# A change to a kernel

A Trainium2 kernel in raw Bass. Each change is traced through the code before it is run; then its result is given, and at the end why.

## The inputs

The reference program's inputs, by name, type and shape:

~~~text
L0_attn_x: float32 [1, 2048, 128]
L0_attn_W_in_o: float32 [128, 512]
L0_attn_b_in_o: float32 [512]
L0_attn_W_out_o: float32 [256, 128]
L0_attn_b_out_o: float32 [128]
L0_attn_W_in_i: float32 [256, 512]
L0_attn_conv_w: float32 [256, 4]
L0_attn_conv_b: float32 [256]
L0_attn_W_xp: float32 [256, 160]
L0_attn_W_dt: float32 [128, 256]
L0_attn_b_dt: float32 [256]
L0_attn_A_log: float32 [256, 16]
L0_attn_D_skip: float32 [256]
L0_attn_W_out_i: float32 [256, 256]
L0_ffn_ln1_w: float32 [128]
L0_ffn_ln1_b: float32 [128]
L0_ffn_q_w: float32 [128, 128]
L0_ffn_q_b: float32 [128]
L0_ffn_k_w: float32 [128, 128]
L0_ffn_k_b: float32 [128]
L0_ffn_v_w: float32 [128, 128]
L0_ffn_v_b: float32 [128]
L0_ffn_o_w: float32 [128, 128]
L0_ffn_o_b: float32 [128]
L0_ffn_ln2_w: float32 [128]
L0_ffn_ln2_b: float32 [128]
L0_ffn_router_w: float32 [128, 16]
L0_ffn_fc1_w: float32 [16, 128, 512]
L0_ffn_fc1_b: float32 [16, 512]
L0_ffn_fc2_w: float32 [16, 512, 128]
L0_ffn_fc2_b: float32 [16, 128]
L1_attn_Wq: float32 [128, 128]
L1_attn_Wk: float32 [128, 128]
L1_attn_Wv: float32 [128, 128]
L1_attn_Wo: float32 [128, 128]
L1_ffn_router_w: float32 [8, 128]
L1_ffn_experts_bias: float32 [8]
L1_ffn_w1: float32 [8, 128, 256]
L1_ffn_w3: float32 [8, 128, 256]
L1_ffn_w2: float32 [8, 256, 128]
L1_ffn_sw1: float32 [1, 128, 256]
L1_ffn_sw3: float32 [1, 128, 256]
L1_ffn_sw2: float32 [1, 256, 128]
~~~

## The kernel

This version passes the check below. Parts that the changes do not touch are left out, as marked.

~~~python
from contextlib import ExitStack
import concourse.bass as bass
from concourse import mybir
ALU = mybir.AluOpType
ACT = mybir.ActivationFunctionType
AX = mybir.AxisListType
F32 = mybir.dt.float32
BF16 = mybir.dt.bfloat16
I32 = mybir.dt.int32
P = 128
T = 2048
D = 128
NT = T // P
CW = 512
NC = T // CW
# ... lines 16 to 18 left out
HALF = T // 2
EPS = 1e-5
NEG = -3.0e38
NH = 16
HD = D // NH
SCORE_SCALE = HD ** -0.5
ROWS = 9 * HD
# ... lines 26 to 28 left out
def ds(i, n):
    return bass.ds(i * n, n)
def program(nc, a, out):
    with ExitStack() as ctx:
        ctx.enter_context(nc.allow_non_contiguous_dma(reason="small per-channel vectors"))
        def sb(name, shape, dt=F32):
            return ctx.enter_context(nc.sbuf_tensor(name, shape, dt))
        def sem(name):
            return ctx.enter_context(nc.semaphore(name))
        arena = sb("arena", [P, 18, T])
        extra = sb("extra", [P, 4112])
        psum_a = ctx.enter_context(nc.psum_tensor("psum_a", [P, T], F32))
        psum_b = ctx.enter_context(nc.psum_tensor("psum_b", [P, T], F32))
        psum_ab = [psum_a, psum_b]
        def slot(i):
            return arena[:, i, :]
        def pair(i):
            return arena[:, i:i + 2, :]
        def tiled(ap):
            return ap.rearrange("p (t d) -> p t d", d=D)
        ident = sb("ident", [P, P])
        ident_bf = sb("ident_bf", [P, P], BF16)
# ... lines 51 to 60 stand in the diff
        w_dt = sb("w_dt", [P, DI])
        w_out_i = sb("w_out_i", [P, NM, DI])
        w_out_o = sb("w_out_o", [P, NM, D])
# ... lines 64 to 75 left out
        carry = sb("carry", [P, NM, NS])
        x_loaded = sem("x_loaded")
        mamba_weights_loaded = sem("mamba_weights_loaded")
# ... lines 79 to 85 stand in the diff
        NORMS = ["ln_a", "ln_b", "ln_b1", "ln_b2", "ln_c", "ln_d"]
        tile_stats, tile_aggr, var_ready, std_ready, rstd_ready, tile_normed = (
# ... lines 88 to 96 left out
        def read_turned(e, xT, filled, read):
            for c in range(NC):
                e.wait_ge(filled, c + 1)
                e.activation(xT[:, c * CW:(c + 1) * CW], psum_a[:, c * CW:(c + 1) * CW], ACT.Copy).then_inc(read, 1)
# ... lines 101 to 182 left out
        def mamba_loads(e):
            e.dma_start(tiled(x_tok), a["L0_attn_x"].rearrange("b (t p) d -> p (b t) d", p=P)).then_inc(x_loaded, 16)
# ... lines 185 to 201 left out
        MAMBA_LOADS = 13
        def row_of(v):
# ... lines 204 to 233 stand in the diff
            e.wait_ge(mamba_weights_loaded, 16 * MAMBA_LOADS)
            e.wait_ge(tile_normed, normed("ln_a"))
            e.tensor_tensor(tiled(x_tok), tiled(x_tok), b_out_row.unsqueeze(1).to_broadcast([P, NT, D]), ALU.add).then_inc(x_scaled, 1)
            def state(step, first=False):
# ... lines 238 to 241 left out
                e.tensor_tensor(hc[:, 0, :], hs[:, 0, :], c_copy, ALU.mult).then_inc(hc0_done, 1)
# ... lines 243 to 245 left out
        def mamba_pe(e):
            e.wait_ge(consts_ready, CONSTS)
# ... lines 248 to 331 left out
        def mamba_act(e):
# ... lines 333 to 335 left out
            def read(n, dst, func, bias=None, m=P):
# ... lines 337 to 388 left out
        def mamba_dve(e):
# ... lines 390 to 423 left out
            for h in range(2):
# ... lines 425 to 429 left out
                def state(n, b, first=False, last=False):
# ... lines 431 to 435 left out
                    for m in range(NM):
                        e.wait_ge(dA_ready, 2 * step + m + 1)
                        start = 0.0 if h == 0 else carry[:, m, bass.ds(n, 1)]
                        e.tensor_tensor_scan(hs[:, m, :], dA[b][:, m, :], dBu[b][:, m, :], start, ALU.mult, ALU.add).then_inc(scan_done, 1)
# ... lines 440 to 447 left out
                    e.tensor_tensor(hc[:, 1, :], hs[:, 1, :], psum_a[:, HALF:T], ALU.mult).then_inc(hc1_done, 1)
# ... lines 449 to 461 left out
                e.tensor_tensor(gate_in[:, :, cols], hs, gate_in[:, :, cols], ALU.mult).then_inc(yg_ready, 1)
                e.wait_ge(yg_ready, h + 1)
            for m in range(NM):
                e.wait_ge(piece_filled, 14 + m)
                e.tensor_tensor(out_i[:, m, :], psum_ab[(13 + m) % 2][:, :], gate_out[m], ALU.mult).then_inc(piece_freed, 1)
            e.wait_ge(piece_filled, 16)
            e.wait_ge(x_scaled, 1)
# ... lines 469 to 544 stand in the diff
            s = Attention()
            s.xT_filled = sem(f"att{L}_xT_filled")
            s.xT_read = sem(f"att{L}_xT_read")
            s.qkv_filled = sem(f"att{L}_qkv_filled")
            s.qkv_read = sem(f"att{L}_qkv_read")
            s.qk_split = sem(f"att{L}_qk_split")
            s.parts_stored = sem(f"att{L}_parts_stored")
            s.ring_filled = sem(f"att{L}_ring_filled")
            s.ring_freed = sem(f"att{L}_ring_freed")
            s.scores_filled = sem(f"att{L}_scores_filled")
            s.exp_done = sem(f"att{L}_exp_done")
            s.context_done = sem(f"att{L}_context_done")
            s.context_read = sem(f"att{L}_context_read")
# ... lines 558 to 570 stand in the diff
            s.m_loaded = [sem(f"att{L}_m_loaded{b}") for b in range(2)]
            s.e_loaded = [sem(f"att{L}_e_loaded{b}") for b in range(2)]
            s.maxrow_loaded = [sem(f"att{L}_maxrow_loaded{b}") for b in range(2)]
# ... lines 574 to 577 left out
            s.q_parts = arena[:, 4:6, :].rearrange("p a n -> p (a n)").bitcast(BF16).rearrange("p (i n) -> p i n", i=4)
            s.k_parts = arena[:, 6:8, :].rearrange("p a n -> p (a n)").bitcast(BF16).rearrange("p (i n) -> p i n", i=4)
            s.full, s.rest = [slot(8), slot(16)], slot(9)
# ... lines 581 to 603 stand in the diff
            e.wait_ge(s.qk_split, 1)
            for i in range(3):
                e.dma_start(s.q_dram[:, i, :, :],
                            s.q_parts[:, i, :]).then_inc(s.parts_stored, 16)
            e.wait_ge(s.qk_split, 2)
# ... lines 609 to 615 stand in the diff
                                s.q_dram[bass.ds(h, 1), :, :, :].rearrange("a i d t -> (a i d) t")).then_inc(done, 16)
                    e.dma_start(k[24 * r:24 * r + 24, b, :],
                                s.k_dram[bass.ds(h, 1), r:r + 3, :, :].rearrange("a i d t -> (a i d) t")).then_inc(done, 16)
            def maxrow(h, b):
                e.wait_ge(s.maxrow_turned, h + 1)
                e.dma_start(s.m_dram[b, :, :], s.mrow[:, b, :]).then_inc(s.maxrow_stored, 16)
# ... lines 622 to 628 stand in the diff
                    load(s.mq, s.mk, h + 3, 1 - b, s.m_loaded[1 - b])
            load(s.mq, s.mk, 0, 0, s.m_loaded[0])
# ... lines 631 to 636 left out
                step(2 * i + 1, 1)
            for h in range(NH - 4, NH - 1):
# ... lines 639 to 661 stand in the diff
                for i in range(4):
                    t = e.transpose(psum_b[:, i * P:(i + 1) * P], s.wt_raw[:, i, :], ident[:, :])
                t.then_inc(s.weights_turned, 1)
                e.wait_ge(s.weights_read, 1)
# ... lines 666 to 673 left out
            for t in range(NT):
                i = e.matmul(psum_b[:, t * P:(t + 1) * P], s.xT[:, t * P:(t + 1) * P], s.w[:, 2, :], start=True, stop=True)
# ... lines 676 to 744 stand in the diff
                if (kind, k, ahead) == ("max", 0, 2):
                    e.wait_ge(s.m_loaded[1], 96)
                ring_wait(AHEAD + n)
# ... lines 748 to 761 stand in the diff
            e.wait_ge(s.ctx_read, 1)
            for t in range(NT):
                i = e.matmul(psum_b[:, t * P:(t + 1) * P], s.ctxT[:, t * P:(t + 1) * P], s.w[:, 3, :], start=True, stop=True)
            i.then_inc(s.out_filled, 1)
        def att_act(e, s):
            if s.wt_raw is not None:
                e.wait_ge(s.weights_turned, 1)
                e.activation(s.w[:, :, :].rearrange("p a n -> p (a n)"), psum_b[:, 0:4 * P], ACT.Copy).then_inc(s.weights_read, 1)
            read_turned(e, s.xT, s.xT_filled, s.xT_read)
            for n, (scale, bias) in enumerate(((SCORE_SCALE, q_b_scaled), (1.0, k_b))):
                e.wait_ge(s.qkv_filled, n + 1)
                if s.L == 0:
                    e.activation(s.full[n], psum_ab[1 - n][:, :], ACT.Identity, scale=scale, bias=bias).then_inc(s.qkv_read, 1)
                else:
                    e.activation(s.full[n], psum_ab[1 - n][:, :], ACT.Copy, scale=scale).then_inc(s.qkv_read, 1)
            if s.L == 1:
# ... lines 778 to 807 stand in the diff
            for n, parts in enumerate((s.q_parts, s.k_parts)):
                e.wait_ge(s.qkv_read, n + 1)
                dve_link(e, e.tensor_copy(parts[:, 0, :], s.full[n]))
# ... lines 811 to 814 left out
            if s.L == 0:
                e.wait_ge(s.qkv_filled, 3)
                e.tensor_tensor(tiled(s.v), tiled(psum_b[:, :]), v_b_row.unsqueeze(1).to_broadcast([P, NT, D]), ALU.add).then_inc(s.qkv_read, 1)
            e.wait_ge(s.qkv_read, 3)
            dve_link(e, e.memset(s.mpart, NEG))
            dve_link(e, e.memset(s.mparts, 0.0))
            e.sem_inc(s.ring_freed, AHEAD)
# ... lines 822 to 871 stand in the diff
        hidden2 = slot(2)
        att0 = attention(0, slot(2), "ln_b1", w_att[0], None)
# ... lines 874 to 893 left out
        def att0_before_pool(e):
            e.wait_ge(attention_weights_loaded, 16 * ATT_LOADS)
            e.wait_ge(tile_normed, normed("ln_b1"))
            e.tensor_tensor(tiled(hidden), tiled(hidden), wide(o_b_row), ALU.add).then_inc(h_biased, 1)
# ... lines 898 to 926 left out
        got = [slot(9), slot(10)]
# ... lines 928 to 939 left out
        before = cut(2560, 512).rearrange("p (t s e) -> p t s e", s=2, e=E0)
        largest, second, index, total, = (cut(3072 + 16 * i, 16) for i in range(4))
# ... lines 942 to 1020 left out
        def moe0_pe(e):
# ... lines 1022 to 1033 left out
            def up(x, pair, b, first=False):
                ps = psum_ab[b]
# ... lines 1036 to 1044 left out
            def down(x, b):
                ps = psum_ab[b]
# ... lines 1047 to 1075 left out
        def moe0_dve(e):
# ... lines 1077 to 1122 left out
            def expert(x, pair, b):
                ps = psum_ab[b]
# ... lines 1125 to 1200 left out
        def moe1_pe(e):
# ... lines 1202 to 1210 left out
            def gate_up(c, b, u, first):
                ps = psum_ab[c % 2]
# ... lines 1213 to 1299 left out
            def add(c, x, u):
                e.wait_ge(down_filled, u + 1)
                for k in range(4):
                    t = 4 * c + k
                    i = e.scalar_tensor_tensor(x3[:, t * D:(t + 1) * D], psum_ab[c % 2][:, k * P:(k + 1) * P],
                                               weight1[:, t, bass.ds(x, 1)], x3[:, t * D:(t + 1) * D], ALU.mult, ALU.add)
                i.then_inc(unit_added, 1)
# ... lines 1307 to 1320 left out
        def _(e):
# ... lines 1322 to 1335 left out
        def _(e):
# ... lines 1337 to 1345 left out
        def _(e):
# ... lines 1347 to 1355 left out
        def _(e):
# ... lines 1357 to 1364 left out
        def _(e):
# ... lines 1366 to 1396 left out
~~~

## The check

Each version is built for the chip and then run in the instruction-level simulator with its race detector on. The run must end, and the outputs must be finite and agree with the reference within bounds. A version can fail by a data race, a semaphore race, a deadlock, NaN or inf, wrong values, a read of memory that it has not written, or a refusal by the build. The simulator fills memory that was never written with NaN and refuses most reads of bytes that still belong to an earlier tile.

## Change 1, to the kernel above

~~~diff
--- before.py
+++ after.py
@@ -51,10 +51,9 @@
         ones_row = sb("ones_row", [1, P])
         ones_bf = sb("ones_bf", [P, P], BF16)
         tri_bf = sb("tri_bf", [P, P], BF16)
-        mask_q = sb("mask_q", [P, P], BF16)
-        mask_k = sb("mask_k", [P, CW], BF16)
+        mask_q = sb("mask_q", [P, 2 * CW], BF16)
         select = sb("select", [96, 2 * NS, P], BF16)
-        sum_groups = sb("sum_groups", [P, 2 * (HD + 1)])
+        sum_groups = sb("sum_groups", [P, 32])
         w_in_o = sb("w_in_o", [P, 2 * DI])
         w_in_i = sb("w_in_i", [P, NM, 2 * DI])
         w_xp = sb("w_xp", [P, NM, P + 2 * NS])
@@ -79,7 +78,6 @@
         attention_weights_loaded = sem("attention_weights_loaded")
         consts_zeroed = sem("consts_zeroed")
         consts_ready = sem("consts_ready")
-        NCONST = 9
         dve_step = sem("dve_step")
         act_step = sem("act_step")
         pool_step = sem("pool_step")
@@ -204,30 +202,28 @@
             return v.rearrange("(a n) -> a n", a=1).to_broadcast([P, v.shape[0]])
         def constants_pool(e):
             for i, (m, v) in enumerate([(ident[:, :], 0.0), (ident_bf[:, :], 0.0), (mask_q[:, :], 0.0),
-                                        (tri_bf[:, :], 1.0), (mask_k[:, :], 0.0), (select[:, :, :], 0.0),
+                                        (tri_bf[:, :], 1.0), (select[:, :, :], 0.0),
                                         (sum_groups[:, :], 0.0), (ones_bf[:, :], 1.0), (ones_row[:, :], 1.0)]):
                 e.memset(m, v).then_inc(consts_zeroed, 1)
-            e.wait_ge(consts_zeroed, 9)
+            e.wait_ge(consts_zeroed, 8)
             for m in (ident, ident_bf):
                 e.affine_select(out=m[:, :], in_=m[:, :], compare_op=ALU.not_equal, fill=1.0, base=0,
                                 pattern=[[-1, P]], channel_multiplier=1).then_inc(consts_ready, 1)
-            e.affine_select(out=mask_q[:, :], in_=mask_q[:, :], compare_op=ALU.is_ge, fill=NEG, base=0,
+            e.affine_select(out=mask_q[:, 2 * CW - P:], in_=mask_q[:, 2 * CW - P:], compare_op=ALU.is_ge, fill=NEG, base=0,
                             pattern=[[-1, P]], channel_multiplier=1).then_inc(consts_ready, 1)
             e.affine_select(out=tri_bf[:, :], in_=tri_bf[:, :], compare_op=ALU.is_ge, fill=0.0, base=0,
                             pattern=[[1, P]], channel_multiplier=-1).then_inc(consts_ready, 1)
-            e.affine_select(out=mask_k[:, :], in_=mask_k[:, :], compare_op=ALU.is_ge, fill=NEG, base=P - CW,
-                            pattern=[[1, CW]], channel_multiplier=-1).then_inc(consts_ready, 1)
             for g in range(3):
-                e.wait_ge(consts_ready, 5 + g)
+                e.wait_ge(consts_ready, 4 + g)
                 e.affine_select(out=select[32 * g:32 * g + 32, :, :], in_=select[32 * g:32 * g + 32, :, :],
                                 compare_op=ALU.not_equal, fill=1.0, base=0,
                                 pattern=[[-1, 2 * NS], [0, P]], channel_multiplier=1).then_inc(consts_ready, 1)
             for g in range(4):
-                e.wait_ge(consts_ready, 8 + g)
+                e.wait_ge(consts_ready, 7 + g)
                 e.affine_select(out=sum_groups[32 * g:32 * g + 32, :], in_=sum_groups[32 * g:32 * g + 32, :],
                                 compare_op=ALU.not_equal, fill=1.0, base=0,
-                                pattern=[[-1, 2 * (HD + 1)]], channel_multiplier=1).then_inc(consts_ready, 1)
-        CONSTS = 12
+                                pattern=[[-1, 32]], channel_multiplier=1).then_inc(consts_ready, 1)
+        CONSTS = 11
         def mamba_pool(e):
             e.wait_ge(consts_ready, CONSTS)
             e.memset(xm[:, :, 0:3], 0.0).then_inc(xm_padded, 1)
@@ -469,76 +465,88 @@
             e.tensor_tensor(x1, psum_ab[15 % 2][:, :], x_tok, ALU.add).then_inc(x1_ready, 1)
             e.wait_ge(x1_ready, 1)
         QT = NT
-        GROUPS = []
+        SCORES, DIAGONAL, FULL = [], {}, {}
         for c in range(NC):
-            for j in range(0, 4 * c, 2):
-                GROUPS.append((c, [(j, CW, 0, 0), (j + 1, CW, CW, 0)]))
-            if c == 0:
-                GROUPS += [(0, [(0, CW, 0, P), (1, CW, CW, 2 * P)]), (0, [(2, CW, 0, 3 * P), (3, CW, CW, 4 * P)])]
-            else:
-                GROUPS += [(c, [(4 * c, 4 * P, 0, P), (4 * c + 1, 3 * P, CW, P)]),
-                           (c, [(4 * c + 2, 2 * P, 0, P), (4 * c + 3, P, 2 * P, P)])]
-        NG = len(GROUPS)
-        NP = NG // 2
-        LAST = [max(g for g in range(NG) if GROUPS[g][0] == c) for c in range(NC)]
-        FIRST = [min(g for g in range(NG) if GROUPS[g][0] == c) for c in range(NC)]
-        MAX_PIECES = [[(0, 0, P, 0), (1, 0, 2 * P, P)]]
-        MAX_PIECES += [[(i, c, min(CW, (i + 1) * P - c * CW), 0)] for i in range(2, QT) for c in range(i // 4 + 1)]
-        NB = 3
-        AHEAD_MAX = 18
-        def step_order(turns, maxima=True, early=True, scores=True):
+            for ks in ((0,), (1,), (2, 3)):
+                SCORES.append((c, [(4 * c + k, k, CW - k * P, (k - ks[0]) * 2 * P) for k in ks], "diagonal", c))
+            for f in range(c):
+                for k in range(4):
+                    SCORES.append((c, [(4 * f + k, k, CW, 0)], "full", c * (c - 1) // 2 + f))
+        NSC = len(SCORES)
+        LOOK = 3
+        assert NSC % LOOK == 0
+        SETS = [(0, [("diagonal", 0)]), (1, [("diagonal", 1), ("full", 0)]), (2, [("diagonal", 2), ("full", 1)]), (2, [("full", 2)]),
+                (3, [("diagonal", 3), ("full", 3)]), (3, [("full", 4), ("full", 5)])]
+        NS_H = len(SETS)
+        SET_OF = {q: n for n, (_, quads) in enumerate(SETS) for q in quads}
+        SET_END = [max(p for p, x in enumerate(SCORES) if x[2:] in quads) for _, quads in SETS]
+        SET_SLOT = [end + (2 if n == 0 else 0) for n, end in enumerate(SET_END)]
+        CHUNK_SET = [max(n for n, s in enumerate(SETS) if s[0] == c) for c in range(NC)]
+        ND, NF = 2, 4
+        def tail(i):
+            return (i % 4 + 1) * P
+        MAX_PIECES = [([(0, 0, P, 0), (2, 0, 3 * P, P), (3, 0, CW, CW)], [(0, 0, 0, P, True), (2, 0, P, 3 * P, True), (3, 0, CW, CW, True)]),
+                      ([(1, 0, 2 * P, 0), (9, 2, 2 * P, 2 * P), (11, 2, CW, CW)],
+                       [(1, 0, 0, 2 * P, True), (9, 1, 2 * P, 2 * P, True), (11, 1, CW, CW, True)]),
+                      ([(8, 2, P, 0), (10, 2, 3 * P, P)], [(8, 1, 0, P, True), (10, 1, P, 3 * P, True)])]
+        MAX_PIECES += [([(i, 0, CW, 0), (i, 1, tail(i), CW)], [(i, 0, 0, CW + tail(i), True)]) for i in range(4, 8)]
+        MAX_PIECES += [([(i, 0, CW, 0), (i, 1, CW, CW)], [(i, 0, 0, 2 * CW, False)]) for i in range(8, 16)]
+        MAX_PIECES += [([(i, 2, CW, 0), (i, 3, tail(i), CW)], [(i, 1, 0, CW + tail(i), True)]) for i in range(12, 16)]
+        NB = 2
+        NMAX = len(MAX_PIECES)
+        AHEAD_MAX = 9
+        SUM_SLOT, TURN_SLOT = 8, 14
+        def step_order(first=False, turns=False, maxima=True, early=True, scores=True):
             def vector_time(x):
                 if x[0] == "max":
-                    return sum(60 + b[2] for b in MAX_PIECES[x[1]]) + (900 if x[1] == len(MAX_PIECES) - 1 else 0)
+                    return sum(150 + read[3] for read in MAX_PIECES[x[1]][1]) + (900 if x[1] == NMAX - 1 else 0)
                 return 200
             order = []
-            queue = [("max", n, 1) for n in range(AHEAD_MAX, len(MAX_PIECES))] if maxima else []
+            queue = [("max", n, 1) for n in range(AHEAD_MAX, NMAX)] if maxima else []
             found = len(queue)
             queue += [("max", n, 2) for n in range(AHEAD_MAX)] if early else []
             if maxima:
-                queue.insert(min(found + 3, len(queue)), ("maxrow", 0, 1))
-            total = sum(vector_time(x) for x in queue) + (NC * 600 if turns else 0)
+                queue.insert(min(found + 2, len(queue)), ("maxrow", 0, 1))
+            total = sum(vector_time(x) for x in queue)
             done = 0
-            for t in range(NG):
-                g = t + 2
-                if g < NG or scores:
-                    order.append(("scores", g % NG, g // NG))
-                while len(queue) > (2 if early else 0) and done < total * (t + 1) / (NG if early else 3 * NG // 5):
+            for t in range(NSC):
+                p = t + LOOK
+                if p < NSC or scores:
+                    order.append(("scores", p % NSC, p // NSC))
+                while queue and done < total * (t + 1) / (NSC if early else 3 * NSC // 5):
                     done += vector_time(queue[0])
                     order.append(queue.pop(0))
-                if t % 2:
-                    order.append(("context", t // 2, 0))
-                    if turns and t in LAST:
-                        done += 600
-                    for c in range(NC - 1):
-                        if turns and t // 2 == LAST[c] // 2 + 1:
-                            order.append(("turn", c, 0))
-            return order + queue + ([("turn", NC - 1, 0)] if turns else [])
+                if turns and t == SUM_SLOT:
+                    order.append(("sum", 0, 0))
+                if turns and t == TURN_SLOT:
+                    order.append(("turn", 0, 0))
+                for n in range(NS_H):
+                    if SET_SLOT[n] == t:
+                        order.append(("context", n, 0))
+            return order + queue
         def ring_of(order):
-            return [x for x in order if x[0] in ("max", "maxrow", "turn")]
-        ORDERS = [step_order(turns=False), step_order(turns=True)]
-        RINGS = [ring_of(order) for order in ORDERS]
-        PAIR = sum(len(ring) for ring in RINGS)
-        assert PAIR % NB == 0
+            return [x for x in order if x[0] in ("max", "maxrow", "sum", "turn")]
         PAIRS = NH // 2
-        LAST_ORDERS = [step_order(turns=False, early=False), step_order(turns=True, maxima=False, early=False, scores=False)]
-        LAST_RINGS = [ring_of(order) for order in LAST_ORDERS]
-        FIRST_RING = ([("max", n, 1) for n in range(len(MAX_PIECES))] + [("max", n, 2) for n in range(3)] + [("maxrow", 0, 1)]
-                      + [("max", n, 2) for n in range(3, AHEAD_MAX)])
-        AHEAD = NB + -len(FIRST_RING) % NB
+        ORDERS = {"first": [step_order(), step_order()],
+                  "mid": [step_order(turns=True), step_order()],
+                  "last": [step_order(turns=True, early=False), step_order(maxima=False, early=False, scores=False)]}
+        RINGS = {kind: [ring_of(order) for order in orders] for kind, orders in ORDERS.items()}
+        LEN_RING = {kind: sum(len(ring) for ring in rings) for kind, rings in RINGS.items()}
+        assert LEN_RING["mid"] % NB == 0
+        FIRST_RING = ([("max", n, 1) for n in range(NMAX)] + [("max", n, 2) for n in range(2)] + [("maxrow", 0, 1)]
+                      + [("max", n, 2) for n in range(2, AHEAD_MAX)])
+        AHEAD = NB
         START = AHEAD + len(FIRST_RING)
-        def is_last(pair):
-            return isinstance(pair, int) and pair == PAIRS - 1
-        def order_of(pair, b):
-            return (LAST_ORDERS if is_last(pair) else ORDERS)[b]
-        def rings_of(pair):
-            return LAST_RINGS if is_last(pair) else RINGS
-        def first_piece(pair, b):
-            return START + pair * PAIR + b * len(rings_of(pair)[0])
-        def phase(pair, b):
-            return (START + b * len(rings_of(pair)[0])) % NB
-        def turned(pair, c):
-            return first_piece(pair, 1) + rings_of(pair)[1].index(("turn", c, 0)) + 1
+        def ring_start(kind, b):
+            return START + {"first": 0, "mid": LEN_RING["first"], "last": LEN_RING["first"]}[kind] + b * len(RINGS[kind][0])
+        def first_piece(kind, pair, b):
+            at = ring_start(kind, b)
+            return at if kind == "first" else at + (pair - 1) * LEN_RING["mid"]
+        def phase(kind, b):
+            return ring_start(kind, b) % NB
+        def summed(pair_after, kind):
+            return first_piece(kind, pair_after, 0) + [x[0] for x in RINGS[kind][0]].index("sum") + 1
+        LAST_SUM = first_piece("last", PAIRS - 1, 1) + len(RINGS["last"][1])
         class Attention:
             pass
         def attention(L, x_in, norm, w_cols, wt_raw):
@@ -558,13 +566,14 @@
             s.maxrow_split = sem(f"att{L}_maxrow_split")
             s.maxrow_turned = sem(f"att{L}_maxrow_turned")
             s.value_staged = sem(f"att{L}_value_staged")
-            s.staging_set = sem(f"att{L}_staging_set")
-            s.weights_turned = sem(f"att{L}_weights_turned")
-            s.weights_read = sem(f"att{L}_weights_read")
+            if wt_raw is not None:
+                s.weights_turned, s.weights_read = sem(f"att{L}_weights_turned"), sem(f"att{L}_weights_read")
             s.ctx_turned = sem(f"att{L}_ctx_turned")
             s.ctx_read = sem(f"att{L}_ctx_read")
             s.out_filled = sem(f"att{L}_out_filled")
-            s.ones_set = sem(f"att{L}_ones_set")
+            s.pool_set = sem(f"att{L}_pool_set")
+            s.mask_done = sem(f"att{L}_mask_done")
+            s.add_done = sem(f"att{L}_add_done")
             s.split_step = sem(f"att{L}_split_step")
             s.recip_ready = sem(f"att{L}_recip_ready")
             s.maxrow_stored = sem(f"att{L}_maxrow_stored")
@@ -581,23 +590,36 @@
             s.v = slot(10)
             s.ctx, s.ctxT = slot(11), slot(3)
             s.mq, s.mk, s.eq, s.ek = (slot(12 + i).bitcast(BF16).rearrange("p (b n) -> p b n", b=2) for i in range(4))
-            s.pt = pair(16).rearrange("p a n -> p (a n)").rearrange("p (b n) -> p b n", b=4)
+            s.pt_diagonal = [slot(4), slot(5)]
+            s.pt_triangles = [arena[:, i:i + 2, :].rearrange("p a n -> p (a n)")[:, 0:4 * (CW + P)].rearrange("p (k w) -> p k w", k=4)[:, :, 0:P]
+                              for i in (4, 5)]
+            s.pt_full = [slot(6), slot(7), slot(16), slot(17)]
             s.vs = extra[:, 0:1024].rearrange("p (b t c) -> p b t c", b=2, c=32)
-            s.oe = slot(9).rearrange("p (c n) -> p c n", c=NC)
-            s.mpart = extra[:, 2048:2112].rearrange("p (t c) -> p t c", c=4)
+            s.oe = [slot(i).rearrange("p (c n) -> p c n", c=NC) for i in (9, 8)]
+            s.oe_sum = slot(2).rearrange("p (c n) -> p c n", c=NC)
+            s.sum_turned = slot(3)[:, 0:CW]
+            s.unread = extra[:, 1024:2048].bitcast(BF16).rearrange("p (b n) -> p b n", b=NB)
+            s.mpart = extra[:, 2048:2080].rearrange("p (t c) -> p t c", c=2)
             s.mneg = extra[:, 2112:2128]
             s.mrest = extra[:, 2128:2144]
             s.mparts = extra[:, 2320:2384].bitcast(BF16)
             s.mrow = extra[0:48, 2176:2304].bitcast(BF16).rearrange("p (b n) -> p b n", b=2)
-            s.recip = extra[:, 2304:2320].rearrange("p (b t k) -> p b t k", b=2, k=2)
+            s.recip = extra[:, 2400:2432].rearrange("p (c t g) -> p c t g", c=NC, g=2)
             s.w = w_cols
             s.wt_raw = wt_raw
             s.L = L
             s.norm = norm
             return s
         def ring(n):
-            return psum_b[:, (n % NB) * CW:(n % NB + 1) * CW]
-        context_bank = psum_b[:, NB * CW:(NB + 1) * CW]
+            return psum_b[:, (n % NB) * 2 * CW:(n % NB + 1) * 2 * CW]
+        context_bank = psum_a[:, 3 * CW:4 * CW]
+        def score_bank(p):
+            return psum_a[:, (p % LOOK) * CW:(p % LOOK + 1) * CW]
+        def probabilities(s, b, kind, quad, k, width):
+            pt = s.pt_diagonal[quad % ND] if kind == "diagonal" else s.pt_full[(2 * b + quad) % NF]
+            return pt[:, (k + 1) * CW - width:(k + 1) * CW]
+        def sets_done(h, n):
+            return NS_H * (h + 1) + n + 1
         def ones_column(b):
             return b * (HD + 1) + HD
         def att_sync(e, s):
@@ -609,7 +631,7 @@
             for i in range(5):
                 e.dma_start(s.k_dram[:, i, :, :], s.k_parts[:, i % 3, :]).then_inc(s.parts_stored, 16)
             e.wait_ge(s.parts_stored, 8 * 16)
-            e.wait_ge(s.ones_set, 1)
+            e.wait_ge(s.pool_set, 1)
             def load(q, k, h, b, done):
                 for r in range(3):
                     e.dma_start(q[24 * r:24 * r + 24, b, :],
@@ -622,7 +644,7 @@
                 e.wait_ge(s.maxrow_stored, 16 * (h + 1))
                 e.dma_start(s.eq[ROWS:ROWS + 3, b, :], s.m_dram[b, :, :].rearrange("(i t) p -> i (t p)", i=3)).then_inc(s.maxrow_loaded[b], 16)
             def step(h, b, load_max=True):
-                e.wait_ge(s.context_done, NP * h + 2)
+                e.wait_ge(s.context_done, NS_H * (h + 1))
                 load(s.eq, s.ek, h + 1, 1 - b, s.e_loaded[1 - b])
                 maxrow(h + 1, 1 - b)
                 if load_max:
@@ -639,23 +661,53 @@
                 step(h, h % 2, load_max=h + 3 < NH)
         def att_pool(e, s):
             e.wait_ge(s.xT_read, NC)
-            e.memset(s.ek[64:ROWS + 3, :, :], 1.0).then_inc(s.ones_set, 1)
-            e.wait_ge(s.ones_set, 1)
-            e.memset(s.vs[:, :, :, :], 0.0).then_inc(s.staging_set, 1)
-            e.wait_ge(s.staging_set, 1)
+            e.memset(s.ek[64:ROWS + 3, :, :], 1.0).then_inc(s.pool_set, 1)
+            e.wait_ge(s.pool_set, 1)
+            e.memset(s.vs[:, :, :, :], 0.0).then_inc(s.pool_set, 1)
+            e.wait_ge(s.pool_set, 2)
             for b in range(2):
-                e.memset(s.vs[:, b, :, ones_column(b):ones_column(b) + 1], 1.0).then_inc(s.staging_set, 1)
+                e.memset(s.vs[:, b, :, ones_column(b):ones_column(b) + 1], 1.0).then_inc(s.pool_set, 1)
             e.wait_ge(s.qkv_read, 3)
             def stage(h, b):
                 e.tensor_copy(s.vs[:, b, :, ones_column(b) - HD:ones_column(b)], tiled(s.v)[:, :, bass.ds(h * HD, HD)]).then_inc(s.value_staged, 1)
-            def later(h, b):
-                e.wait_ge(s.context_done, NP * (h - 1) + 2)
-                stage(h, b)
+            e.wait_ge(s.parts_stored, 8 * 16)
+            e.memset(arena[:, 4:6, :], 0.0).then_inc(s.pool_set, 1)
             stage(0, 0)
             stage(1, 1)
-            with e.Fori(1, NH // 2) as i:
-                later(2 * i, 0)
-                later(2 * i + 1, 1)
+            def causal(h, c):
+                e.wait_ge(s.exp_done, LOOK + NSC * h + [p for p, x in enumerate(SCORES) if x[2:] == ("diagonal", c)][-1] + 1)
+                e.affine_select(out=s.pt_triangles[c % ND], in_=s.pt_triangles[c % ND], compare_op=ALU.is_ge, fill=0.0, base=0,
+                                pattern=[[0, 4], [1, P]], channel_multiplier=-1).then_inc(s.mask_done, 1)
+            def add(kind, pair, c):
+                e.wait_ge(s.context_read, 1 + NC * (2 * pair + 1) + c + 1)
+                if kind != "first":
+                    e.wait_ge(s.ring_filled, summed(pair, kind))
+                e.tensor_tensor(s.oe_sum[:, c, :], s.oe[0][:, c, :], s.oe[1][:, c, :], ALU.add).then_inc(s.add_done, 1)
+            def step(kind, pair, b):
+                h = 2 * pair + b
+                if kind != "first" or b == 1:
+                    if kind != "last" or b == 0:
+                        e.wait_ge(s.context_done, NS_H * (h + 1))
+                        stage(h + 1, 1 - b)
+                causal(h, 0)
+                causal(h, 1)
+                if b == 1:
+                    add(kind, pair, 0)
+                    add(kind, pair, 1)
+                causal(h, 2)
+                if b == 1:
+                    add(kind, pair, 2)
+                causal(h, 3)
+            step("first", 0, 0)
+            step("first", 0, 1)
+            add("first", 0, 3)
+            with e.Fori(1, PAIRS - 1) as i:
+                step("mid", i, 0)
+                step("mid", i, 1)
+                add("mid", i, 3)
+            step("last", PAIRS - 1, 0)
+            step("last", PAIRS - 1, 1)
+            add("last", PAIRS - 1, 3)
         def att_pe(e, s):
             if s.wt_raw is not None:
                 e.wait_ge(tile_normed, normed(s.norm) - NC + 1)
@@ -676,69 +728,73 @@
             i.then_inc(s.qkv_filled, 1)
             e.wait_ge(s.qkv_read, 3)
             e.sem_inc(s.ring_filled, AHEAD)
-            e.sem_inc(s.context_done, 2)
+            e.sem_inc(s.context_done, NS_H)
             def ring_wait(at):
                 e.wait_ge(s.ring_freed, at - NB + 1)
             def ring_piece(h, b, n, x):
                 ps, kind, k = ring(n), x[0], x[1]
                 if kind == "max":
-                    for i, c, width, at in MAX_PIECES[k]:
-                        diagonal = c == i // 4
+                    for i, c, width, at in MAX_PIECES[k][0]:
                         m = e.matmul(ps[:, at:at + width], s.mq[0:ROWS, b, i * P:(i + 1) * P], s.mk[0:ROWS, b, c * CW:c * CW + width],
-                                     start=True, stop=not diagonal)
-                        if diagonal:
-                            m = e.matmul(ps[:, at + width - P:at + width], ident_bf[:, :], mask_q[:, :], start=False, stop=True)
+                                     start=True, stop=True)
                 else:
                     e.wait_ge(s.maxrow_split, h + 1)
                     m = e.transpose(ps[:, 0:64].bitcast(BF16), s.mparts[:, :], ident_bf[:, :])
                 m.then_inc(s.ring_filled, 1)
-            def scores_group(h, b, g):
-                c, blocks = GROUPS[g]
-                e.wait_ge(s.exp_done, NG * h + g + 1)
-                for j, width, at, masked in blocks:
-                    ps = psum_a[:, (g % 2) * HALF + at:(g % 2) * HALF + at + width]
-                    m = e.matmul(ps, s.ek[0:ROWS + 3, b, j * P:(j + 1) * P], s.eq[0:ROWS + 3, b, (c + 1) * CW - width:(c + 1) * CW],
-                                 start=True, stop=not masked)
-                    if masked:
-                        m = e.matmul(ps[:, 0:masked], ident_bf[:, :], mask_k[:, CW - masked:CW], start=False, stop=True)
+            def scores(h, b, p):
+                c, blocks, kind, quad = SCORES[p]
+                e.wait_ge(s.exp_done, NSC * h + p + 1)
+                for j, k, width, at in blocks:
+                    m = e.matmul(score_bank(p)[:, at:at + width], s.ek[0:ROWS + 3, b, j * P:(j + 1) * P],
+                                 s.eq[0:ROWS + 3, b, (c + 1) * CW - width:(c + 1) * CW], start=True, stop=True)
                 m.then_inc(s.scores_filled, 1)
-            def context(h, b, p):
-                c = GROUPS[2 * p][0]
-                e.wait_ge(s.exp_done, NG * h + 2 * p + 4)
-                if 2 * p == FIRST[c]:
+            def context(h, b, n):
+                c, quads = SETS[n]
+                e.wait_ge(s.exp_done, LOOK + NSC * h + SET_END[n] + 1)
+                if quads[0][0] == "diagonal":
+                    e.wait_ge(s.mask_done, NC * h + c + 1)
                     e.wait_ge(s.context_read, NC * h + c + 1)
-                for g in (2 * p, 2 * p + 1):
-                    for j, width, at, masked in GROUPS[g][1]:
-                        k = j % 4
-                        m = e.matmul(context_bank[32 * k:32 * k + 32, CW - width:CW], s.vs[:, b, j, :], s.pt[:, g % 4, at:at + width],
-                                     start=(j < 4), stop=(j >= 4 * c), skip_group_check=True)
+                for kind, quad in quads:
+                    for k in range(4):
+                        if kind == "diagonal":
+                            j = 4 * c + k
+                        else:
+                            j = 4 * (quad - c * (c - 1) // 2) + k
+                        m = e.matmul(context_bank[32 * k:32 * k + 32, :], s.vs[:, b, j, :], probabilities(s, b, kind, quad, k, CW),
+                                     start=(kind == "diagonal"), stop=(n == CHUNK_SET[c]), skip_group_check=True)
                 m.then_inc(s.context_done, 1)
-            def turn(pair, c, n):
-                e.wait_ge(s.context_read, NC * (2 * pair + 1) + c + 2)
+            def sum_pair(pair, n):
+                e.wait_ge(s.add_done, NC * (pair + 1))
+                for c in range(NC):
+                    m = e.matmul(ring(n)[32 * c:32 * c + 32, 0:CW], sum_groups[:, :], s.oe_sum[:, c, :], start=True, stop=True)
+                m.then_inc(s.ring_filled, 1)
+            def turn(n, sum_number):
+                e.wait_ge(s.ring_freed, sum_number)
                 for t in range(4):
-                    m = e.matmul(ring(n)[:, 32 * t:32 * t + 2 * (HD + 1)], s.oe[:, c, t * P:(t + 1) * P], sum_groups[:, :],
-                                 start=True, stop=True)
+                    m = e.transpose(ring(n)[:, t * P:(t + 1) * P], s.sum_turned[:, t * P:(t + 1) * P], ident[:, :])
                 m.then_inc(s.ring_filled, 1)
-            def step(pair, b):
+            def step(kind, pair, b):
                 h, idx = 2 * pair + b, 0
-                for kind, k, ahead in order_of(pair, b):
-                    if kind == "scores":
+                for what, k, ahead in ORDERS[kind][b]:
+                    if what == "scores":
                         if ahead and k == 0:
                             e.wait_ge(s.e_loaded[1 - b], 96 * (pair + b + 1))
                             e.wait_ge(s.maxrow_loaded[1 - b], 16 * (pair + b + 1))
-                        scores_group(h + ahead, (b + ahead) % 2, k)
-                    elif kind == "context":
+                        scores(h + ahead, (b + ahead) % 2, k)
+                    elif what == "context":
                         if k == 0:
                             e.wait_ge(s.value_staged, h + 1)
                         context(h, b, k)
                     else:
-                        if kind == "max" and ahead == 2 and k == 0:
+                        if what == "max" and ahead == 2 and k == 0:
                             e.wait_ge(s.m_loaded[b], 96 * (pair + 2))
-                        ring_wait(first_piece(pair, b) + idx)
-                        if kind == "turn":
-                            turn(pair, k, phase(pair, b) + idx)
+                        ring_wait(first_piece(kind, pair, b) + idx)
+                        if what == "sum":
+                            sum_pair(pair - 1, phase(kind, b) + idx)
+                        elif what == "turn":
+                            turn(phase(kind, b) + idx, summed(pair, kind))
                         else:
-                            ring_piece(h + ahead, (b + ahead) % 2, phase(pair, b) + idx, (kind, k))
+                            ring_piece(h + ahead, (b + ahead) % 2, phase(kind, b) + idx, (what, k))
                         idx += 1
             e.wait_ge(s.m_loaded[0], 96)
             for n, (kind, k, ahead) in enumerate(FIRST_RING):
@@ -748,14 +804,20 @@
                 ring_piece(ahead - 1, ahead - 1, AHEAD + n, (kind, k))
             e.wait_ge(s.e_loaded[0], 96)
             e.wait_ge(s.maxrow_loaded[0], 16)
-            scores_group(0, 0, 0)
-            scores_group(0, 0, 1)
-            with e.Fori(0, PAIRS - 1) as i:
-                step(i, 0)
-                step(i, 1)
-            step(PAIRS - 1, 0)
-            step(PAIRS - 1, 1)
-            e.wait_ge(s.ring_freed, turned(PAIRS - 1, NC - 1))
+            for p in range(LOOK):
+                scores(0, 0, p)
+            step("first", 0, 0)
+            step("first", 0, 1)
+            with e.Fori(1, PAIRS - 1) as i:
+                step("mid", i, 0)
+                step("mid", i, 1)
+            step("last", PAIRS - 1, 0)
+            step("last", PAIRS - 1, 1)
+            ring_wait(LAST_SUM)
+            sum_pair(PAIRS - 1, LAST_SUM)
+            ring_wait(LAST_SUM + 1)
+            turn(LAST_SUM + 1, LAST_SUM + 1)
+            e.wait_ge(s.ring_freed, LAST_SUM + 2)
             for t in range(NT):
                 i = e.transpose(psum_a[:, t * P:(t + 1) * P], s.ctx[:, t * P:(t + 1) * P], ident[:, :])
             i.then_inc(s.ctx_turned, 1)
@@ -778,30 +840,41 @@
                 e.wait_ge(s.qkv_filled, 3)
                 e.activation(s.v, psum_b[:, :], ACT.Copy).then_inc(s.qkv_read, 1)
             e.wait_ge(s.qkv_read, 3)
-            e.sem_inc(s.exp_done, 2)
+            e.sem_inc(s.exp_done, LOOK)
+            e.wait_ge(s.pool_set, 5)
             e.sem_inc(s.context_read, 1)
-            def read_context(pair, c):
-                e.wait_ge(s.context_done, NP * (2 * pair) + LAST[c] // 2 + 3)
-                e.wait_ge(s.ring_filled, turned(pair - 1, c))
-                e.activation(s.oe[:, c, :], context_bank, ACT.Copy).then_inc(s.context_read, 1)
-            def exp_group(h, g):
-                width = sum(w for _, w, _, _ in GROUPS[g][1])
-                e.wait_ge(s.scores_filled, NG * h + g + 1)
-                e.wait_ge(s.context_done, NP * h + g // 2 + 1)
-                e.activation(s.pt[:, g % 4, 0:width], psum_a[:, (g % 2) * HALF:(g % 2) * HALF + width], ACT.Exp).then_inc(s.exp_done, 1)
-            def step(pair, b, last=False):
-                for g in range(2, NG + 2):
-                    if g < NG or not last:
-                        exp_group(2 * pair + b + g // NG, g % NG)
-                    if b == 0 and g - 2 in LAST:
-                        read_context(pair, LAST.index(g - 2))
-            exp_group(0, 0)
-            exp_group(0, 1)
-            with e.Fori(0, PAIRS - 1) as i:
-                step(i, 0)
-                step(i, 1)
-            step(PAIRS - 1, 0)
-            step(PAIRS - 1, 1, last=True)
+            def read_context(kind, pair, b, c):
+                e.wait_ge(s.context_done, sets_done(2 * pair + b, CHUNK_SET[c]))
+                if kind != "first":
+                    e.wait_ge(s.add_done, NC * (pair - 1) + c + 1)
+                e.activation(s.oe[b][:, c, :], context_bank, ACT.Copy).then_inc(s.context_read, 1)
+            def exp_piece(h, b, p):
+                c, blocks, kind, quad = SCORES[p]
+                e.wait_ge(s.scores_filled, NSC * h + p + 1)
+                if blocks[0][1] == 0:
+                    before, per = (quad - ND, NC) if kind == "diagonal" else (quad - NF, NC * (NC - 1) // 2)
+                    e.wait_ge(s.context_done, sets_done(h if before >= 0 else h - 1, SET_OF[kind, before % per]))
+                for j, k, width, at in blocks:
+                    m = e.activation(probabilities(s, b, kind, quad, k, width), score_bank(p)[:, at:at + width], ACT.Exp)
+                m.then_inc(s.exp_done, 1)
+            def step(kind, pair, b):
+                for p in range(NSC):
+                    exp_piece(2 * pair + b, b, p)
+                    if p == LOOK - 1 and b == 1:
+                        read_context(kind, pair, 0, NC - 1)
+                    if p == LOOK - 1 and b == 0 and kind != "first":
+                        read_context("first" if kind == "second" else "mid", pair - 1, 1, NC - 1)
+                    for c in range(NC - 1):
+                        if p == SET_SLOT[CHUNK_SET[c]] + LOOK:
+                            read_context("first" if kind == "first" else "mid", pair, b, c)
+            step("first", 0, 0)
+            step("first", 0, 1)
+            with e.Fori(1, PAIRS - 1) as i:
+                step("mid", i, 0)
+                step("mid", i, 1)
+            step("last", PAIRS - 1, 0)
+            step("last", PAIRS - 1, 1)
+            read_context("last", PAIRS - 1, 1, NC - 1)
             e.wait_ge(s.ctx_turned, 1)
             e.activation(s.ctxT, psum_a[:, :], ACT.Copy).then_inc(s.ctx_read, 1)
         def att_dve(e, s, finish):
@@ -822,50 +895,61 @@
             def link(h, k, ins):
                 ins.then_inc(s.split_step, 1)
                 e.wait_ge(s.split_step, 4 * h + k + 1)
-            def ring_read(pair, b, ps, number, x):
-                h = 2 * pair + b + x[2]
+            def ring_read(pair, b, n, number, x):
+                h, ps = 2 * pair + b + x[2], ring(n)
                 e.wait_ge(s.ring_filled, number + 1)
                 if x[0] == "max":
-                    for i, c, width, at in MAX_PIECES[x[1]]:
-                        m = e.tensor_reduce(s.mpart[:, i, c:c + 1], ps[:, at:at + width], AX.X, ALU.max)
+                    for i, c, at, length, masked in MAX_PIECES[x[1]][1]:
+                        if masked:
+                            m = e.tensor_tensor_reduce(s.unread[:, n % NB, at:at + length], ps[:, at:at + length], mask_q[:, 2 * CW - length:], 1.0, NEG,
+                                                       ALU.add, ALU.max, s.mpart[:, i, c:c + 1])
+                        else:
+                            m = e.tensor_reduce(s.mpart[:, i, c:c + 1], ps[:, at:at + length], AX.X, ALU.max)
                     m.then_inc(s.ring_freed, 1)
-                    if x[1] == len(MAX_PIECES) - 1:
+                    if x[1] == NMAX - 1:
                         e.wait_ge(s.ring_freed, number + 1)
                         link(h, 0, e.tensor_reduce(s.mneg, s.mpart, AX.X, ALU.max, negate=True))
                         link(h, 1, e.tensor_copy(s.mparts[:, 0:16], s.mneg))
                         link(h, 2, e.tensor_tensor(s.mrest, s.mneg, s.mparts[:, 0:16], ALU.subtract))
                         link(h, 3, e.tensor_copy(s.mparts[:, 16:32], s.mrest))
                         e.tensor_tensor(s.mparts[:, 32:48], s.mrest, s.mparts[:, 16:32], ALU.subtract).then_inc(s.maxrow_split, 1)
-                elif x[0] == "maxrow":
+                else:
                     e.tensor_copy(s.mrow[:, (b + 1) % 2, :], ps[0:48, 0:64].bitcast(BF16)).then_inc(s.maxrow_turned, 1)
                     e.wait_ge(s.maxrow_turned, h + 1)
                     e.sem_inc(s.ring_freed, 1)
-                else:
-                    c = x[1]
-                    got = ps[:, 0:P].rearrange("p (t k) -> p t k", k=32)[:, :, 0:2 * (HD + 1)].rearrange("p t (g j) -> p t g j", g=2)
-                    e.reciprocal(s.recip[:, c % 2, :, :], got[:, :, :, HD]).then_inc(s.recip_ready, 1)
-                    e.wait_ge(s.recip_ready, NC * pair + c + 1)
-                    e.tensor_tensor(tiled(s.ctx)[:, 4 * c:4 * c + 4, bass.ds(2 * pair * HD, 2 * HD)].rearrange("p t (g j) -> p t g j", g=2),
-                                    got[:, :, :, 0:HD], s.recip[:, c % 2, :, :].unsqueeze(3).to_broadcast([P, 4, 2, HD]),
-                                    ALU.mult).then_inc(s.ring_freed, 1)
-            def add_context(pair, c):
-                e.wait_ge(s.context_done, NP * (2 * pair + 1) + LAST[c] // 2 + 3)
-                e.tensor_tensor(s.oe[:, c, :], s.oe[:, c, :], context_bank, ALU.add).then_inc(s.context_read, 1)
-            def step(pair, b):
-                idx = 0
-                for x in order_of(pair, b):
-                    if x[0] == "context" and b == 1 and 2 * x[1] + 1 in LAST:
-                        add_context(pair, LAST.index(2 * x[1] + 1))
-                    elif x[0] in ("max", "maxrow", "turn"):
-                        ring_read(pair, b, ring(phase(pair, b) + idx), first_piece(pair, b) + idx, x)
-                        idx += 1
+            def sum_read(n, number):
+                e.wait_ge(s.ring_filled, number + 1)
+                e.tensor_copy(s.sum_turned, ring(n)[:, 0:CW]).then_inc(s.ring_freed, 1)
+            def turn_read(pair, n, number):
+                e.wait_ge(s.ring_filled, number + 1)
+                got = ring(n)[:, 0:CW].rearrange("p (t c k) -> p c t k", t=4, c=NC)
+                e.reciprocal(s.recip, got[:, :, :, 0:2 * (HD + 1)].rearrange("p c t (g j) -> p c t g j", g=2)[:, :, :, :, HD]).then_inc(s.recip_ready, 1)
+                e.wait_ge(s.recip_ready, pair + 1)
+                for g in range(2):
+                    m = e.tensor_tensor(s.ctx.rearrange("p (c t d) -> p c t d", c=NC, d=D)[:, :, :, bass.ds(2 * pair * HD + g * HD, HD)],
+                                        got[:, :, :, g * (HD + 1):g * (HD + 1) + HD],
+                                        s.recip[:, :, :, g].unsqueeze(3).to_broadcast([P, NC, 4, HD]), ALU.mult)
+                m.then_inc(s.ring_freed, 1)
+            def step(kind, pair, b):
+                for idx, x in enumerate(RINGS[kind][b]):
+                    n, number = phase(kind, b) + idx, first_piece(kind, pair, b) + idx
+                    if x[0] == "sum":
+                        sum_read(n, number)
+                    elif x[0] == "turn":
+                        turn_read(pair - 1, n, number)
+                    else:
+                        ring_read(pair, b, n, number, x)
             for n, x in enumerate(FIRST_RING):
-                ring_read(-1, 1, ring(AHEAD + n), AHEAD + n, x)
-            with e.Fori(0, PAIRS - 1) as i:
-                step(i, 0)
-                step(i, 1)
-            step(PAIRS - 1, 0)
-            step(PAIRS - 1, 1)
+                ring_read(-1, 1, AHEAD + n, AHEAD + n, x)
+            step("first", 0, 0)
+            step("first", 0, 1)
+            with e.Fori(1, PAIRS - 1) as i:
+                step("mid", i, 0)
+                step("mid", i, 1)
+            step("last", PAIRS - 1, 0)
+            step("last", PAIRS - 1, 1)
+            sum_read(LAST_SUM, LAST_SUM)
+            turn_read(PAIRS - 1, LAST_SUM + 1, LAST_SUM + 1)
             e.wait_ge(s.out_filled, 1)
             finish(e, s)
         hidden = slot(0)
~~~

### Trace

1. Hunks in order.
 - Constants: `mask_q` becomes [P, 1024] bf16, `mask_k` goes, `sum_groups` becomes [P, 32].
 - `NCONST` goes. Pool constants: 8 memsets, `CONSTS` 11.
 - Schedule: `SCORES`, `SETS`, `MAX_PIECES` with separate reads, NB 2, new orders and ring numbering.
 - Semaphores: `pool_set`, `mask_done`, `add_done` arrive; `ones_set` and `staging_set` go.
 - Buffers: `pt_diagonal` slots 4, 5; `pt_full` 6, 7, 16, 17; `oe` 9, 8; `oe_sum` 2; `sum_turned` 3; `unread`, `recip` in `extra`. Ring: two 2-bank halves of `psum_b`; scores: `psum_a` banks 0-2; context: bank 3.
 - SP: `pool_set` and `NS_H` waits. Pool: causal masks and head-pair adds. PE: scores, context, sum, turn. ACT: reads every context. DVE: masked max, sum and turn reads.

2. Constants. Memsets: ident, ident_bf, mask_q, tri_bf, select, sum_groups, ones_bf, ones_row = 8, matching `wait_ge(consts_zeroed, 8)`. Ready: 4, then 3 selects (waits 4, 5, 6), then 4 groups (waits 7..10) = 11. `mask_q` keeps p - j >= 0 in its last 128 columns, which is key <= query. `sum_groups` becomes four stacked 32x32 identities. Net growth is about 0.8 KiB per partition; the total cannot be formed.

3. Maxima. Piece 0 writes 0:128, 128:512 and 512:1024, so no matmul crosses a bank. Tiles 9 and 11 read chunk 2 in piece 1, tiles 8 and 10 in piece 2, tiles 4-7 combine chunks 0 and 1, and 12-15 combine 2 and 3. Every causal key range is covered, and unused `mpart` cells hold NEG from the memset. The mask slice `mask_q[:, 2 * CW - length:]` always ends on the triangle. `tensor_tensor_reduce` has one PSUM and one SBUF input, an SBUF bf16 output and an fp32 accumulator cell. That satisfies the one-PSUM-input rule in the Trainium skill's PSUM page. The builder's argument order is not visible.

4. Does reuse of `unread` race? Slot n%2 recurs two pieces later, and DVE waits `ring_filled`, which PE raises only after `ring_freed` reached at - 1. The chain closes it.

5. Ring numbers. NMAX = 3+4+8+4 = 19; FIRST_RING = 19+9+1 = 29; START = 31. First-kind rings are 20+20, mid 22+20 = 42, last 13+0. Mid pair 1 starts at 71, last at 71+6*42 = 323, LAST_SUM = 336. The even mid length keeps `phase` valid. `ring_wait(at)` demands freed >= at-1, so item at-2 was read. At n = 0 this is 1 against the seeded 2.

6. Scores. NSC = 12+24 = 36, divisible by 3. Piece g waits exp_done g+1; after the exp of g-3 the value is 3+(g-3)+1 = g+1. Diagonal k=2,3 sit at 0:256 and 256:384 in one bank.

7. Sets. SET_END = 2, 9, 16, 20, 27, 35; slots 4, 9, 16, 20, 27, 35; CHUNK_SET = 0, 1, 3, 5. The context matmul reads all 512 columns of each diagonal block, while exp writes only CW - k*P. Are the left columns unwritten or stale? Pool runs `e.memset(arena[:, 4:6, :], 0.0)` after `parts_stored` 128, and ACT waits `pool_set` 5 (1+1+2+1). Nothing later writes them: triangles are at k*640, i.e. 0, 640, 1280, 1920, exactly the first computed columns. Zeros persist.

8. Accumulation: each k uses its own quadrant; the diagonal uses start=True and the full blocks add. Set 1 puts stop=True on matmuls before further adds. The Trainium skill's PSUM page says the last flag has no effect, and `skip_group_check=True` is given.

9. Buffer reuse by ACT. Diagonal 2 waits set 0 of the same head; diagonal 0 gives before = -2, %4 = 2, set 2 of the previous head. Full index is (6h+q) mod 4 = (2b+q)%4; full 0 waits full 2 of the previous head (set 3), full 3 waits full 5 (set 5), full 4 waits full 0 (set 1). For h=0, `sets_done(-1, 5)` = 6 equals the seed. Slots 6, 7, 8, 9, 16 held split data; `pool_set` 5 follows its stores, so those writers are finished.

10. Does the causal mask cover all it must? `causal` waits the last diagonal piece of c (2, 5, 12, 23), keeps w - p >= 0, and context waits `mask_done` 4h+c+1. Future scores are now exponentiated before being replaced. A future score would have to exceed the row maximum by about 88 to overflow; nothing printed suggests such data. The select discards the value.

11. Cycle check, head h. PE slot 4: scores 7, then context 0. ACT: exp 7, then read c0. Context 0 needs the prior c3 read, done after exp 2. Slot 9: scores 12, context 1 needs the c0 read (ACT p=7). Slots 16 and 20 give c2, read at p=23; slot 27 needs that read and causal 3 (exp 23). Pool at b=1: causal 0,1, add 0 (p=7), add 1 (p=12), causal 2 (exp 12), add 2 (p=23), causal 3. Context 3 needs only causal 2. No cycle appears.

12. Pool staging: `context_done` 6(h+1) means head h-1 is finished, then stage(h+1) into 1-b. Heads 0, 1, then 2..15 give 16 increments, and PE waits h+1. The ones columns precede `pool_set` 5, which precedes the exps and so every context.

13. Adds and sums. add(pair, c) waits context_read 1+4(2pair+1)+c+1, right after that read. From pair 1 it waits `summed(pair, kind)`, the sum of the previous pair, so `oe_sum` is not overwritten early. `sum_pair(pair-1)` at slot 8 waits add_done 4*pair. ACT overwrites `oe` only past add_done 4(pair-1)+c+1. The moved c3 read in mid i=1 asks for 4*(-1)+4 = 0, harmless.

14. Turn. The sum gives partition 32c+j; transposes yield t*128+32c+j, matching `(t c k)`. Denominators are at j=8 and 17. `recip` has 32 elements, outputs have three free dims, and ctx index 4c+t is right. Turn waits freed = sum number + 1, so `sum_turned` is written. DVE's next overwrite follows its turn read.

15. Slot 2 (`x_in` in layer 0) and slot 3 are reused. The layer-0 input is dead after its transposes. Whether layer 1 or hidden lines keep slot 2, or `extra` 1024:2048 and 2400:2432, alive is in left-out lines.

16. Tail: freed 338 covers items 336 and 337. All exps and reads precede that sum, so `psum_a` and `psum_b` are free for the last transposes and output matmuls.

17. Weighing: no failure follows from the printed lines. The riskiest new access is context reading whole diagonal blocks, closed by `e.memset(arena[:, 4:6, :], 0.0)` with `e.wait_ge(s.pool_set, 5)`. Remaining risk is hidden aliasing of slot 2 or `extra`, and the builder's view of `tensor_tensor_reduce`. The forecast is a pass.

Verdict before the run: it passes the check (chance of passing: 75 in 100).

### Result

The version produced NaN or inf.

~~~text
NonfiniteError: dt.float32@psum_a_set:[[2048, 128], [1, 512]]_acted has 67 nonfinite elements, 0.10223388671875%
~~~

## Trying a fix

Step 10 names the fault and dismisses it: `Exp` reads raw future scores. Of 128 × 512 = 65,536 activated values, 67 (0.1022%) likely overflow; a nonfinite operand would poison a whole row or column. Dropping the `mask_k` matmul did it; the scores need masking in PSUM before `Exp` runs.

~~~diff
--- before.py
+++ after.py
@@ -747,5 +747,7 @@
                 for j, k, width, at in blocks:
                     m = e.matmul(score_bank(p)[:, at:at + width], s.ek[0:ROWS + 3, b, j * P:(j + 1) * P],
-                                 s.eq[0:ROWS + 3, b, (c + 1) * CW - width:(c + 1) * CW], start=True, stop=True)
+                                 s.eq[0:ROWS + 3, b, (c + 1) * CW - width:(c + 1) * CW], start=True, stop=(kind == "full"))
+                    if kind == "diagonal":
+                        m = e.matmul(score_bank(p)[:, at:at + P], mask_q[:, 2 * CW - P:], ident_bf[:, :], start=False, stop=True)
                 m.then_inc(s.scores_filled, 1)
             def context(h, b, n):
~~~

As stationary operand, the last 128 columns of `mask_q` arrive transposed: `NEG` is added where the key exceeds the query, so `Exp` gives zero there. Each diagonal block closes its group before the next `start=True` in its bank, and `scores_filled` still rises once per piece. No buffer or semaphore is added. The remaining risk is a later fault in the sums, turns or hidden aliasing of slot 2, which the early stop concealed. Chance of passing: 77 in 100.

The patched version passed the check.

The pass confirms that masking the triangle before `Exp` cures the fault; the patched version was not run on a chip. It gives back part of the change: 16 mask matmuls per head return to PE. With zeros already there, Pool's select and the `mask_done` wait look redundant. "would poison a whole row or column" holds for NaN only: an infinite operand can give -inf scores, whose exponential is 0.

## Why change 1 failed

Subtracting a maximum bounds an exponential only over the values that the maximum covers. The maximum put into `eq` covers causal keys only (`mask_q` in `tensor_tensor_reduce`), so nothing bounds a future score minus that maximum. Before the change, the matmul with `mask_k` put NEG on those scores in PSUM. The rule is arithmetic in the code plus the finiteness check on ACT's result.

On a chip the infs would likely be harmless: they lie only in the triangle, which `affine_select` with `fill=0.0` replaces before context waits on `mask_done`. That is read from the code, not run.

The trace in hindsight. Step 10 reached the place and closed it wrongly: "A future score would have to exceed the row maximum by about 88 to overflow; nothing printed suggests such data. The select discards the value." The first half assumed small data without any bound. The `MAX_PIECES` maxima are causal, so row 0 is normalised by its single key while up to 127 future keys in its tile reach the exp.

The second half looked only at what context reads, although the check also fails on an inf in the result of ACT's own instruction. The size of the excess cannot be computed from the printed lines, but the missing bound can be seen.

Step 17 then left this risk out and named the whole-block context read as the riskiest access. The patched version keeps that read as it was and passes. The recounted ring numbers (29, 31, 71, 323, 336), set slots and constant counts hold.

To carry over. When a mask moves from before an exponential to after it, check that the subtracted maximum also covers the masked keys. If it does not, the subtraction no longer bounds the exp at those keys, and a checker that inspects each result can see inf even where a later select discards it.
